# A change to a kernel

A Trainium2 kernel in raw Bass. Each change is traced through the code before it is run; then its result is given, and at the end why.

## The inputs

From the reference program:

~~~python
kernel_name = 'mk_flamingo_gated_d2_seqx_r4_d2bd43'
~~~

The reference program's inputs, by name, type and shape:

~~~text
x: float32 [128, 128, 256]
ctx_1024: float32 [128, 128, 256]
mask_BxSxS2_ik1: int32 [128, 128, 128]
g_xattn: float32 [2]
g_ffn: float32 [2]
L0_ffn_kernel: bfloat16 [256, 256]
L0_ffn_input_scale: float32 [1]
L0_ffn_kernel_scale: float32 [1]
L0_ffn_bias: bfloat16 [256]
L1_xattn_Wq: float32 [256, 256]
L1_xattn_bq: float32 [256]
L1_xattn_Wk: float32 [256, 256]
L1_xattn_bk: float32 [256]
L1_xattn_Wv: float32 [256, 256]
L1_xattn_bv: float32 [256]
L1_xattn_Wo: float32 [256, 256]
L1_xattn_bo: float32 [256]
L1_ffn_weight: float32 [256, 256]
L1_ffn_gamma: float32 [256]
L1_ffn_beta: float32 [256]
~~~

## The kernel

This version passes the check below. Parts that the changes do not touch are left out, as marked.

~~~python
from contextlib import ExitStack
import concourse.bass as bass
from concourse import mybir
FP32 = mybir.dt.float32
BF16 = mybir.dt.bfloat16
I32 = mybir.dt.int32
U32 = mybir.dt.uint32
ALU = mybir.AluOpType
ACT = mybir.ActivationFunctionType
AX = mybir.AxisListType
P = 128
D = 256
H = 16
DH = D // H
G = 4
HG = H // G
DC = D // P
VW = DH + 1
RING = 4
UNROLL = 2 * RING
EPS = 1e-5
SCALE = float(DH) ** -0.5
MASKED = -float(2 ** 100)
ROUND = 1.5 * 2.0 ** 23
# ... lines 25 to 29 left out
EXPONENT = 0x7F800000
QMAX = 127.0
THRESHOLD = 0.7
def build(nc, x, ctx, mask, g_xattn, g_ffn, f8_kernel, in_scale, kernel_scale, f8_bias,
          wq, bq, wk, bk, wv, bv, wo, bo, w_tern, gamma, beta, out):
    NB = x.shape[0]
    x_d = x.rearrange("b s d -> s b d")
    ctx_d = ctx.rearrange("b s d -> s b d")
    mask_d = mask.rearrange("b q k -> q b k")
    out_d = out.rearrange("b s d -> s b d")
    def rows(v):
        return v.rearrange("(a n) -> a n", a=1).partition_broadcast(P)
    stack = ExitStack()
    with stack:
        def sb(name, shape, dt):
            return stack.enter_context(nc.sbuf_tensor(name, shape, dt))
        def ps(name, shape, dt):
            return stack.enter_context(nc.psum_tensor(name, shape, dt))
        def sem(name):
            return stack.enter_context(nc.semaphore(name))
        X = sb("X", [P, NB * D], FP32)
        identf = sb("identf", [P, P], FP32)
        ident = sb("ident", [P, P], BF16)
        gate = sb("gate", [P, 4], FP32)
# ... lines 54 to 70 left out
        U = [sb(f"U{n}", [P, 4, P], FP32)[:, :, :] for n in range(RING)]
        UM = [sb(f"UM{n}", [P, 4, 2, P], FP32)[:, :, :, :] for n in range(RING)]
# ... lines 73 to 77 left out
        A_T_LAST = (NB - 14) // 2
        def a_t(p):
            return xn_flat if p % 2 == 1 and p <= A_T_LAST else spare[:, 0:2 * D]
        ctx_pair = [sb(f"ctx{n}", [P, 2, DC, P], FP32)[:, :, :, :] for n in range(RING // 2)]
        ctx_T = [ctx_pair[n // 2][:, n % 2] for n in range(RING)]
        a_ctx = [t.rearrange("p c t -> p (c t)") for t in ctx_T]
        a_xn = [sb(f"xn{n}", [P, D], FP32)[:, :] for n in range(2)]
        V = [sb(f"V{n}", [P, H, VW], FP32) for n in range(RING)]
# ... lines 86 to 89 left out
        mask_T = [t[:, 4 * P:5 * P] for t in sh_mask_T]
        attn_T = sb("attn_T", [P, G, P], FP32)
        st6 = sb("st6", [P, 6], FP32)
        st6f = sb("st6f", [P, 6], FP32)
        st6_b = [sb(f"st6_b{n}", [P, 12], FP32) for n in range(2)]
        nmax = sb("nmax", [P, H], FP32)
        rden = sb("rden", [P, H], FP32)
        attn = sb("attn", [P, D], FP32)
        ff_xy = sb("ff_xy", [P, 2, D], BF16)
        a_y = [sb(f"ff_y{n}", [P, 2, D], BF16)[:, :, :] for n in range(2)]
        n2 = [t.rearrange("p b n -> p (b n)").bitcast(FP32) for t in a_y]
        ff_t, ff_e = n2
        ff_qq = sb("ff_qq", [P, 2, D], BF16)
        ff_qT2 = sb("ff_qT2", [P, 2 * DC, P], BF16)
        cn_nT = ff_xy[:, :, :].rearrange("p c n -> p (c n)").bitcast(FP32).rearrange("p (c t) -> p c t", c=DC)
        mask_i = [sb(f"mask_i{n}", [P, P], I32)[:, :] for n in range(2)]
        mask_b = [sb(f"mask_b{n}", [P, P], BF16)[:, :] for n in range(RING)]
        heads_eo = sb("heads_eo", [P, 2], FP32)
        a_stat = sb("a_stat", [P, 2, 4, 2], FP32)
        a_rstd = sb("a_rstd", [P, 2, 4], FP32)
        a_shift = sb("a_shift", [P, 2, 4], FP32)
        a_var = sb("a_var", [P, 4], FP32)
        zero_col = sb("zero_col", [P, 1], FP32)
        a_nmax = sb("a_nmax", [P, 2, H], FP32)
        k_pair = [t.rearrange("p (c b) t -> p c b t", b=2) for t in U]
        kT = [k_pair[n // 2][:, :, n % 2, :] for n in range(UNROLL)]
        q_pair = [UM[3][:, n * DC:(n + 1) * DC, :, :] for n in range(2)]
        qT = [q_pair[n // 2][:, :, n % 2, :] for n in range(RING)]
        k_eo = [UM[2][:, n * DC:(n + 1) * DC, :, :] for n in range(2)]
        q_eo = [UM[n // 2][:, n % 2 * DC:(n % 2 + 1) * DC, :, :] for n in range(RING)]
        c_x = [a_probs[n // 2][:, n % 2 * HG:(n % 2 + 1) * HG, :].rearrange("p h t -> p (h t)") for n in range(RING)]
# ... lines 121 to 128 left out
        bank_t = [ps(f"bank_t{n}", [P, 512], FP32) for n in range(2)]
        bank_o = ps("bank_o", [P, 512], FP32)
        bank_m = ps("bank_m", [P, 512], FP32)
        bank_tb = [b[:, :].bitcast(BF16) for b in bank_t]
        bank_y = [b.rearrange("p h t -> p (h t)") for b in bank_max + bank_exp]
        bank_x = [b[:, :] for b in (*bank_t, bank_o, bank_m)]
        scratch = UM[0][:, :, :, :].rearrange("p c e t -> p (c e t)")
        scratch2 = UM[1][:, :, :, :].rearrange("p c e t -> p (c e t)")
        ones = a_probs[0][:, 0, :]
        bv_cols = attn_T[:, 0:DC, :]
        block = stack.enter_context(nc.Block())
        CONSTS = 19
        consts_in = sem("consts_in")
        weights_in = sem("weights_in")
        ident_made = sem("ident_made")
        gates_made = sem("gates_made")
        set_w_T = sem("set_w_T")
        set_w_out = sem("set_w_out")
        tern_sum = sem("tern_sum")
        tern_tot = sem("tern_tot")
        tern_made = sem("tern_made")
        bv_made = sem("bv_made")
        bv_out = sem("bv_out")
        setup_done = sem("setup_done")
        pass_end = sem("pass_end")
        pool_own = sem("pool_own")
        vec_own = sem("vec_own")
        x_in = [sem(f"x_in{n}") for n in range(UNROLL)]
        ctx_in = [sem(f"ctx_in{n}") for n in range(RING)]
        mask_in = [sem(f"mask_in{n}") for n in range(2)]
        ctx_T_out = [sem(f"ctx_T_out{n}") for n in range(RING)]
        sh_T_in = [sem(f"sh_T_in{n}") for n in range(2)]
        mask_T_in = [sem(f"mask_T_in{n}") for n in range(2)]
        a_stats = sem("a_stats")
        a_stats_got = sem("a_stats_got")
        a_norm = sem("a_norm")
        a_xn_made = sem("a_xn_made")
        a_in_Td = sem("a_in_Td")
        a_in_out = sem("a_in_out")
        a_masked = sem("a_masked")
        a_v_made = sem("a_v_made")
        a_max_scores = sem("a_max_scores")
        a_max_made = sem("a_max_made")
        a_shift_made = sem("a_shift_made")
        a_scores = sem("a_scores")
        a_probs_made = sem("a_probs_made")
        a_attn_made = sem("a_attn_made")
        a_attn_out = sem("a_attn_out")
        a_attn_back = sem("a_attn_back")
        a_attn_normed = sem("a_attn_normed")
        a_x_added = sem("a_x_added")
        a_fx_made = sem("a_fx_made")
        a_ff_scaled = sem("a_ff_scaled")
# ... lines 182 to 231 left out
        A_LO, A_HI = -7, NB + 9
        A_ALONE = NB - 1
        AB = A_ALONE + 7
        B_ALONE = A_HI - AB
        B_LO, B_HI = -7, NB + 8
        def step_of(run, i):
            run(i, i % UNROLL, lambda off: 0 <= i + off < NB)
        def both_passes(run_a, run_b, settle=lambda: None):
            for i in range(A_LO, A_ALONE):
# ... lines 241 to 248 left out
            for i in range(B_ALONE, B_HI):
                step_of(run_b, i)
                if i < 9 or i >= NB - 8:
                    settle()
        def steps_c(run, lo, hi):
            for i in range(lo, hi):
                run(i, i % RING, lambda off: 0 <= i + off < NB // 2)
        def xs(b):
            return X[:, b * D:(b + 1) * D]
        def xs2(b):
            return X[:, b * D:(b + 2) * D]
        x_view = X[:, :].rearrange("p (b n) -> p b n", n=D)
        def col(t, b):
            return t[:, b:b + 1]
        def x_landed(b):
            return x_in[b % UNROLL], 16 * (b // UNROLL + 1)
        def ctx_landed(b, again):
            return ctx_in[b % RING], 16 * (again * NB // RING + b // RING + 1)
        def sh_T_landed(b, again):
            return sh_T_in[b % 2], 16 * (again * NB // 2 + b // 2 + 1)
        def mask_T_landed(b):
            return mask_T_in[b % 2], 16 * (b // 2 + 1)
        def ctx_T_landed(b):
            return ctx_T_out[b % RING], 16 * (b // RING + 1)
        def upto(n):
            return min(max(n, 0), NB)
        def a_stats_by(i):
            return 2 * upto(i + 6) + 2 * upto(i - 2)
        def b_stats_by(i):
            return 2 * upto(i - 4) + 2 * upto(i + 8)
        def mask_landed(b):
            return mask_in[b % 2], 16 * (b // 2 + 1)
        @block.sync
        def _(sp):
            for tile, src in ((gate[:, 0:2], rows(g_xattn)), (gate[:, 2:4], rows(g_ffn)),
                              (scales[:, 0:1], rows(in_scale)), (scales[:, 1:2], rows(kernel_scale)),
                              (f8_bias_bc[:, :], rows(f8_bias)),
# ... lines 286 to 288 left out
                              *((t[:, c:c + 1], v[c % DC * P:(c % DC + 1) * P].rearrange("(p a) -> p a", a=1))
                                for t, c, v in ((gb_T[:, 0, :], 0, gamma), (gb_T[:, 0, :], 1, gamma),
                                                (gb_T[:, 1, :], 0, beta), (gb_T[:, 1, :], 1, beta),
                                                (bqk_T, 0, bq), (bqk_T, 1, bq), (bqk_T, 2, bk), (bqk_T, 3, bk),
                                                (bv_T, 0, bv), (bv_T, 1, bv)))):
                sp.dma_start(tile, src).then_inc(consts_in, 16)
            for n, w in enumerate((wq, wk, wv, wo, w_tern)):
                sp.dma_start(X[:, (NB - 10 + 2 * n) * D:(NB - 8 + 2 * n) * D].rearrange("p (c n) -> p c n", c=DC),
                             w.rearrange("(c p) n -> p c n", p=P)).then_inc(weights_in, 16)
            def step_a(i, k, live):
                if i == 13:
                    sp.wait_ge(tern_made, 1)
                if live(3):
                    if live(-1):
                        sp.wait_ge(a_v_made, i)
                    sp.dma_start(a_ctx[(k + 3) % RING], ctx_d[:, i + 3, :]).then_inc(ctx_in[(k + 3) % RING], 16)
                if live(7):
                    sp.dma_start(xs(i + 7), x_d[:, i + 7, :]).then_inc(x_in[(k + 7) % UNROLL], 16)
                if live(0):
                    sp.wait_ge(a_in_out, i + 1)
                    sp.dma_start(out_d[:, i, :], U[k % RING][:, DC:2 * DC, :].rearrange("p c t -> p (c t)"))\
                      .then_inc(ctx_T_out[k % RING], 16)
                    sp.wait_ge(a_shift_made, i + 1)
                    sp.dma_start(sh_T[k % 2].rearrange("p (b t) -> p b t", b=4), sh, transpose=True)\
                      .then_inc(sh_T_in[k % 2], 16)
            def step_b(i, k, live):
                if live(4):
                    if i < 0:
                        sp.wait_ge(a_v_made, NB + i + 1)
                        sp.wait_ge(*ctx_T_landed(NB + i))
                    else:
                        sp.wait_ge(b_v_proj, i + 1)
                    sp.dma_start(a_ctx[k % RING], out_d[:, i + 4, :]).then_inc(ctx_in[k % RING], 16)
                if live(3):
                    if live(1):
                        sp.wait_ge(b_mask_made, i + 2)
                    sp.dma_start(mask_i[(k + 1) % 2], mask_d[:, i + 3, :]).then_inc(mask_in[(k + 1) % 2], 16)
                if live(0):
                    sp.wait_ge(b_mask_made, i + 1)
                    if live(-2):
                        sp.wait_ge(b_exp_seeded, 2 * i - 2)
                    sp.dma_start(mask_T[k % 2], mask_b[k % RING], transpose=True).then_inc(mask_T_in[k % 2], 16)
                    sp.wait_ge(b_shift_made, i + 1)
                    if live(-2):
                        sp.wait_ge(b_scores, 2 * i - 2)
                    sp.dma_start(sh_T[k % 2].rearrange("p (b t) -> p b t", b=4), sh, transpose=True)\
                      .then_inc(sh_T_in[k % 2], 16)
            for i in range(A_LO, A_HI):
                step_of(step_a, i)
            for i in range(B_LO, B_HI):
                step_of(step_b, i)
            sp.drain().then_inc(pass_end, 1)
            sp.wait_ge(pass_end, 5)
            for i in range(NB // 2):
                sp.wait_ge(c_x_done, i + 1)
                sp.dma_start(out_d[:, 2 * i:2 * i + 2, :], x_view[:, 2 * i:2 * i + 2, :]).then_inc(stored[i % RING], 16)
            for n in range(RING):
                sp.wait_ge(stored[n], 16 * (NB // 2 // RING))
        @block.gpsimd
        def _(pool):
            own = [0]
            def mine(ins):
                own[0] += 1
                ins.then_inc(pool_own, 1)
            def settle():
                pool.wait_ge(pool_own, own[0])
            mine(nc.gpsimd.memset(ident[:, :], 0.0))
            mine(nc.gpsimd.memset(identf[:, :], 0.0))
            settle()
            for m in (ident, identf):
                nc.gpsimd.affine_select(out=m[:, :], in_=m[:, :], compare_op=ALU.not_equal, fill=1.0, base=0,
                                        pattern=[[-1, P]], channel_multiplier=1).then_inc(ident_made, 1)
            mine(nc.gpsimd.memset(eps_col[:, 0:1], EPS))
            mine(nc.gpsimd.memset(eps_col[:, 1:2], -0.5))
            mine(nc.gpsimd.memset(zero_col[:, :], 0.0))
            mine(nc.gpsimd.memset(sh, 0.0))
            mine(nc.gpsimd.memset(ones_b, 1.0))
            for v in V:
                mine(nc.gpsimd.memset(v[:, :, :], 1.0))
            settle()
            sh_v = sh.rearrange("p (b i r) -> p i b r", b=4, i=4)
            def top_of_shift(k2):
                top = a_nmax[:, k2, :].rearrange("p (i b) -> p i b", i=4)
                mine(nc.gpsimd.tensor_copy(sh_v[:, :, :, 0], top))
                settle()
                return nc.gpsimd.tensor_tensor(sh_v[:, :, :, 1], top, sh_v[:, :, :, 0], ALU.subtract)
            def step_a(i, k, live):
                odd = k % 2 == 1
                if odd and (live(3) or live(-5)):
                    s = k // 2 % 2
                    lo, hi = 0 if live(-5) else 2, 4 if live(3) else 2
                    pool.wait_ge(a_stats, a_stats_by(i - 1))
                    mine(nc.gpsimd.tensor_tensor(a_var[:, lo:hi], a_stat[:, s, lo:hi, 1],
                                                 eps_col[:, 0:1].broadcast_to([P, hi - lo]), ALU.add))
                    nc.gpsimd.tensor_tensor(a_shift[:, s, lo:hi], zero_col[:, 0:1].broadcast_to([P, hi - lo]),
                                            a_stat[:, s, lo:hi, 0], ALU.subtract).then_inc(a_stats_got, 1)
# ... lines 385 to 388 left out
                    nc.gpsimd.tensor_tensor(a_shift[:, s, lo:hi], a_shift[:, s, lo:hi], a_rstd[:, s, lo:hi], ALU.mult)\
                      .then_inc(a_norm, 1)
                if live(1):
                    s = (k + 1) % RING
                    pool.wait_ge(a_in_out, i + 2)
                    mine(nc.gpsimd.tensor_scalar(UM[s][:, :, 0, :], U[s][:, :, :], heads_eo[:, 0:1], 0.0,
                                                 ALU.mult, ALU.add))
                    nc.gpsimd.tensor_scalar(UM[s][:, :, 1, :], U[s][:, :, :], heads_eo[:, 1:2], 0.0,
                                            ALU.mult, ALU.add).then_inc(a_masked, 1)
                if live(-3):
                    pool.wait_ge(a_attn_normed, i - 2)
                    nc.gpsimd.tensor_tensor(xs(i - 3), xs(i - 3), attn[:, :], ALU.add).then_inc(a_x_added, 1)
                if live(1):
                    nc.gpsimd.tensor_scalar(V[s][:, :, 0:DH], a_ctx[s].rearrange("p (h d) -> p h d", d=DH),
                                            gate[:, 0:1], 0.0, ALU.mult, ALU.add).then_inc(a_v_made, 1)
                if live(0):
                    if live(-1):
                        pool.wait_ge(*sh_T_landed(i - 1, 0))
                    pool.wait_ge(a_max_made, 2 * i + 2)
                    top_of_shift(k % 2).then_inc(a_shift_made, 1)
                if odd and live(-7):
                    pool.wait_ge(a_grid_made, (i - 7) // 2 + 1)
                    grid_of = a_t((i - 7) // 2)
                    nc.gpsimd.tensor_tensor(grid_of, grid_of, a_e, ALU.add).then_inc(a_grid_added, 1)
            def step_b(i, k, live):
                odd = k % 2 == 1
                s = k // 2 % 2
                if odd and (live(5) or live(-7)):
                    lo, hi = 0 if live(-7) else 2, 4 if live(5) else 2
                    pool.wait_ge(b_stats, b_stats_by(i - 1))
                    mine(nc.gpsimd.tensor_tensor(a_var[:, lo:hi], a_stat[:, s, lo:hi, 1],
                                                 eps_col[:, 0:1].broadcast_to([P, hi - lo]), ALU.add))
                    nc.gpsimd.tensor_tensor(a_shift[:, s, lo:hi], zero_col[:, 0:1].broadcast_to([P, hi - lo]),
                                            a_stat[:, s, lo:hi, 0], ALU.subtract).then_inc(b_stats_got, 1)
                    settle()
                    mine(nc.gpsimd.tensor_tensor(a_rstd[:, s, lo:hi], a_var[:, lo:hi],
                                                 eps_col[:, 1:2].broadcast_to([P, hi - lo]), ALU.pow))
                    settle()
                    if live(-7):
                        mine(nc.gpsimd.tensor_tensor(rstd4[:, i - 7:i - 5], a_rstd[:, s, 0:2],
                                                     zero_col[:, 0:1].broadcast_to([P, 2]), ALU.add))
                        nc.gpsimd.tensor_tensor(shift4[:, i - 7:i - 5], a_shift[:, s, 0:2], a_rstd[:, s, 0:2],
                                                ALU.mult).then_inc(b_n2_ready, 1)
                    if live(5):
                        nc.gpsimd.tensor_tensor(a_shift[:, s, 2:4], a_shift[:, s, 2:4], a_rstd[:, s, 2:4], ALU.mult)\
                          .then_inc(b_n1_made, 1)
                if live(1):
                    if odd:
                        pool.wait_ge(b_qk_made, i + 3)
                    mine(nc.gpsimd.tensor_scalar(k_eo[(k + 1) % 2][:, :, 0, :], kT[(k + 1) % UNROLL], heads_eo[:, 0:1],
                                                 0.0, ALU.mult, ALU.add))
                    nc.gpsimd.tensor_scalar(k_eo[(k + 1) % 2][:, :, 1, :], kT[(k + 1) % UNROLL], heads_eo[:, 1:2], 0.0,
                                            ALU.mult, ALU.add).then_inc(b_masked, 1)
                if live(0):
                    for e in range(2):
                        mine(nc.gpsimd.tensor_scalar(q_eo[k % RING][:, :, e, :], qT[k % RING], heads_eo[:, e:e + 1], 0.0,
                                                     ALU.mult, ALU.add))
                    mine(nc.gpsimd.tensor_tensor(xs(i), xs(i), bo_bc[:, :], ALU.add))
                if live(-7):
                    pool.wait_ge(b_n2_made, i - 6)
                    mine(nc.gpsimd.tensor_tensor(n2[k % 2], n2[k % 2], gamma_bc[:, :], ALU.mult))
                    settle()
                    nc.gpsimd.tensor_tensor(n2[k % 2], n2[k % 2], beta_bc[:, :], ALU.add).then_inc(b_n2_scaled, 1)
                if live(0):
                    if live(-1):
                        pool.wait_ge(*sh_T_landed(i - 1, 1))
                    else:
                        pool.wait_ge(*sh_T_landed(NB - 1, 0))
                    pool.wait_ge(b_max_made, i + 1)
                    top_of_shift(k % 2).then_inc(b_shift_made, 1)
            both_passes(step_a, step_b, settle)
            pool.wait_ge(scale_in, 1)
            nc.gpsimd.partition_all_reduce(nmax[:, 1:2], nmax[:, 0:1], P, bass.bass_isa.ReduceOp.max)\
              .then_inc(scale_all, 1)
            pool.drain().then_inc(pass_end, 1)
            pool.wait_ge(pass_end, 5)
        @block.scalar
        def _(act):
            act.wait_ge(consts_in, 16 * CONSTS)
            nc.scalar.activation(gate[:, :], gate[:, :], ACT.Tanh).then_inc(gates_made, 1)
            for n in range(4):
                act.wait_ge(set_w_T, n + 1)
                nc.scalar.activation(wT[n][:, :, :].rearrange("p c n -> p (c n)"), bank_t[n % 2][:, :], ACT.Copy)\
                  .then_inc(set_w_out, 1)
            act.wait_ge(set_w_T, 5)
            nc.scalar.activation(tern[:, :, :].rearrange("p c n -> p (c n)"), bank_t[0][:, :], ACT.Copy)\
              .then_inc(tern_made, 1)
            def attn_copy():
                return nc.scalar.activation(attn_T[:, :, :].rearrange("p g t -> p (g t)"), bank_o[:, :], ACT.Copy)
            def exp_of(n):
                return nc.scalar.activation(a_probs[n], exp_pair[:, :, :, :].rearrange("p i h t -> p (i h) t"), ACT.Exp,
                                            scale=SCALE)
            def normed(dst, b, s, n):
                return nc.scalar.activation(dst, xs(b), ACT.Identity, bias=a_shift[:, s, n:n + 1],
                                            scale=a_rstd[:, s, n:n + 1])
            def step_a(i, k, live):
                odd = k % 2 == 1
                if odd and live(2):
                    normed(a_xn[1], i + 2, (k // 2 + 1) % 2, 3).then_inc(a_xn_made, 1)
                if not odd and live(-5):
                    normed(ff_xy[:, 1, :], i - 5, (k + 7) // 2 % 2, 1).then_inc(a_fx_made, 1)
                if live(-2):
                    act.wait_ge(a_scores, 2 * (i - 2) + 1)
                    exp_of(1).then_inc(a_probs_made, 1)
                if live(1):
                    if live(-3):
                        act.wait_ge(*ctx_T_landed(i - 3))
                    act.wait_ge(a_in_Td, i + 2)
                    nc.scalar.activation(U[(k + 1) % RING][:, :, :].rearrange("p c t -> p (c t)"), bank_t[0][:, :],
                                         ACT.Copy).then_inc(a_in_out, 1)
                if odd and live(-9):
                    if live(-13):
                        act.wait_ge(a_y_used, (i - 13) // 2 + 1)
                    act.wait_ge(a_fy_made, (i - 9) // 2 + 1)
                    nc.scalar.activation(a_y[(k + 7) // 2 % 2].rearrange("p b n -> p (b n)"), bank_m[:, :],
                                         ACT.Copy, scale=scales[:, 3:4]).then_inc(a_y_out, 1)
                if not odd and live(-6):
                    p = (i - 6) // 2
                    if p > A_T_LAST:
                        act.wait_ge(a_fq_made, p)
                    elif p >= 2:
                        act.wait_ge(a_fq_made, p - 1)
                    act.wait_ge(a_fx_made, p + 1)
                    nc.scalar.activation(a_t(p), ff_xy[:, :, :].rearrange("p b n -> p (b n)"), ACT.Copy,
                                         scale=scales[:, 2:3]).then_inc(a_ff_scaled, 1)
                if live(-2):
                    act.wait_ge(a_scores, 2 * (i - 2) + 2)
# ... lines 516 to 518 left out
                if odd and live(-5):
                    if live(-7):
                        act.wait_ge(a_ff_scaled, (i - 7) // 2 + 1)
                    normed(ff_xy[:, 0, :], i - 5, k // 2 % 2, 0)
                if not odd and live(2):
                    normed(a_xn[0], i + 2, (k // 2 + 1) % 2, 2).then_inc(a_xn_made, 1)
                if not odd and live(-8):
                    act.wait_ge(a_fq_Td, (i - 8) // 2 + 1)
                    nc.scalar.activation(ff_qT2[:, :, :].rearrange("p c t -> p (c t)"), bank_tb[1][:, 4 * P:8 * P],
                                         ACT.Copy, scale=F8_UP).then_inc(a_fq_out, 1)
                if live(-2):
                    act.wait_ge(a_attn_made, i - 1)
                    attn_copy().then_inc(a_attn_out, 1)
            def exp_seed(ring):
                return nc.scalar.activation(exp_pair[:, :, :, :].rearrange("p i h t -> p (i h) t"),
                                            mask_T[ring].rearrange("p (o t) -> p o t", o=1).broadcast_to([P, H // 2, P]),
                                            ACT.Copy)
            def step_b(i, k, live):
                odd = k % 2 == 1
                if live(5) and not live(4):
                    act.wait_ge(b_primed, 1)
                if live(-2):
                    act.wait_ge(b_scores, 2 * (i - 2) + 1)
                    exp_of(1).then_inc(b_probs_made, 1)
                if live(-2):
                    act.wait_ge(b_probs_made, 2 * (i - 2) + 1)
                    exp_seed(k % 2).then_inc(b_exp_seeded, 1)
                if not odd and live(4):
                    act.wait_ge(b_n1_made, (i + 4) // 2 + 1)
                    for n in range(2):
                        normed(a_xn[n], i + 4 + n, (k // 2 + 1) % 2, 2 + n).then_inc(b_xn_made, 1)
                if live(-7):
                    if odd:
                        act.wait_ge(b_n2_ready, (i - 7) // 2 + 1)
                    if live(-9):
                        act.wait_ge(b_n2_used, i - 8)
                    nc.scalar.activation(n2[k % 2], xs(i - 7), ACT.Identity, bias=col(shift4, i - 7),
                                         scale=col(rstd4, i - 7)).then_inc(b_n2_made, 1)
                if live(1):
                    act.wait_ge(b_v_proj, i + 2)
                    nc.scalar.activation(V[(k + 1) % RING][:, :, 0:DH],
                                         bank_m[:, 0:D].rearrange("p (h d) -> p h d", d=DH), ACT.Copy)\
                      .then_inc(b_v_out, 1)
                if live(-2):
                    act.wait_ge(b_scores, 2 * (i - 2) + 2)
                    exp_of(0).then_inc(b_probs_made, 1)
                if live(-3):
                    act.wait_ge(b_cn_Td, i - 2)
                    nc.scalar.activation(cn_nT.rearrange("p c t -> p (c t)"), bank_t[1][:, D:2 * D], ACT.Copy)\
                      .then_inc(b_cn_out, 1)
                if live(-1):
                    act.wait_ge(*mask_T_landed(i - 1))
                    if live(-2):
                        act.wait_ge(b_probs_made, 2 * (i - 2) + 2)
                    exp_seed((k + 1) % 2).then_inc(b_exp_seeded, 1)
                if live(4):
                    act.wait_ge(b_in_Td, i + 5)
                    nc.scalar.activation(xn_T[:, :, k % 2, :], bank_t[0][:, 0:D].rearrange("p (c t) -> p c t", c=DC),
                                         ACT.Copy).then_inc(b_in_out, 1)
                if live(-2):
                    act.wait_ge(b_attn_made, i - 1)
                    attn_copy().then_inc(b_attn_out, 1)
            both_passes(step_a, step_b)
            act.drain().then_inc(pass_end, 1)
            act.wait_ge(pass_end, 5)
            def step_c(i, k, live):
                if live(0):
                    act.wait_ge(c_Td, i + 1)
                    for c in range(DC):
                        last = nc.scalar.activation(c_f[k][:, c, :, :],
                                                    bank_x[k].rearrange("p (b c t) -> p c b t", b=2, c=DC)[:, c],
                                                    ACT.Identity, bias=gb_T[:, 1, c:c + 1], scale=gb_T[:, 0, c:c + 1])
                    last.then_inc(c_out, 1)
                if live(3):
                    nc.scalar.activation(c_x[(k + 3) % RING][:, 0:D], xs(2 * i + 6), ACT.Identity,
                                         bias=col(shift4, 2 * i + 6), scale=col(rstd4, 2 * i + 6))\
                      .then_inc(c_normed, 1)
            steps_c(step_c, -3, NB // 2)
        @block.vector
        def _(vec):
            own = [0]
            def mine(ins):
                own[0] += 1
                ins.then_inc(vec_own, 1)
                return own[0]
            def settle(n=None):
                vec.wait_ge(vec_own, own[0] if n is None else n)
            v = nc.vector
            a_stats_done, b_stats_done = [0], [0]
            def a_stat_of(ins):
                a_stats_done[0] += 1
                ins.then_inc(a_stats, 1)
                return a_stats_done[0]
            def edge():
                settle()
                vec.wait_ge(a_stats, a_stats_done[0])
                if b_stats_done[0]:
                    vec.wait_ge(b_stats, b_stats_done[0])
            def b_stat_of(ins):
                b_stats_done[0] += 1
                ins.then_inc(b_stats, 1)
                return b_stats_done[0]
            mine(v.memset(ones, 1.0))
            mine(v.memset(a_stat[:, :, :, :], 1.0))
            mine(v.memset(bank_o[:, :], 0.0))
            vec.wait_ge(consts_in, 16 * CONSTS)
            v.tensor_copy(bv_cols, bv_T[:, :].rearrange("p (c o) -> p c o", o=1).broadcast_to([P, DC, P]))\
             .then_inc(bv_made, 1)
            mine(v.reciprocal(scales[:, 2:3], scales[:, 0:1]))
            mine(v.reciprocal(inv_sk[:, :], scales[:, 1:2]))
            mine(v.tensor_tensor(scales[:, 3:4], scales[:, 0:1], scales[:, 1:2], ALU.mult))
            settle()
            mine(v.tensor_scalar(scales[:, 3:4], scales[:, 3:4], 1.0 / (F8_UP * F8_DOWN), None, ALU.mult))
            vec.wait_ge(ident_made, 2)
            eo = identf[:, :].rearrange("p (a e d) -> p a e d", e=2, d=DH)
            for e in range(2):
                mine(v.tensor_reduce(heads_eo[:, e:e + 1], eo[:, :, e, :], axis=AX.XY, op=ALU.max))
            def round_f8(dst, t, e):
                mine(v.tensor_scalar(e.bitcast(U32), t.bitcast(U32), EXPONENT, None, ALU.bitwise_and))
                settle()
                mine(v.tensor_scalar(e, e, F8_LEAST, F8_ROUND, ALU.max, ALU.mult))
                settle()
                mine(v.tensor_tensor(t, t, e, ALU.add))
                settle()
                return v.tensor_tensor(dst, t, e, ALU.subtract)
            for c in range(DC):
                mine(v.tensor_scalar(ff_t[:, :], f8_w[:, c, :], inv_sk[:, :], None, ALU.mult))
                settle()
                mine(round_f8(attn[:, :], ff_t[:, :], ff_e[:, :]))
                settle()
                mine(v.scalar_tensor_tensor(ff_e[:, :], attn[:, :], -1.0, attn[:, :], ALU.mult, ALU.max))
                settle()
                mine(v.tensor_scalar(ff_e[:, :], ff_e[:, :], F8_MOST, None, ALU.is_le))
# ... lines 652 to 654 left out
                settle()
                mine(v.scalar_tensor_tensor(f8_w[:, c, :], ff_t[:, :], 0.0, attn[:, :], ALU.mult, ALU.add))
                settle()
            vec.wait_ge(weights_in, 16 * 5)
            wt = X[:, (NB - 2) * D:NB * D]
            absw = scratch2[:, 2 * D:4 * D]
            mine(v.scalar_tensor_tensor(absw, wt, -1.0, wt, ALU.mult, ALU.max))
            settle()
            v.reduce_sum(nmax[:, 0:1], absw, AX.X).then_inc(tern_sum, 1)
            vec.wait_ge(tern_tot, 1)
            mine(v.tensor_scalar(nmax[:, 1:2], bank_m[:, 0:1], 1.0 / (D * D), THRESHOLD, ALU.mult, ALU.mult))
# ... lines 666 to 669 left out
            settle()
            mine(v.reduce_sum(nmax[:, 3:4], kept, AX.X))
            mine(v.tensor_tensor(kept, absw, kept, ALU.mult))
            settle()
            mine(v.reduce_sum(nmax[:, 4:5], kept, AX.X))
            mine(v.tensor_scalar(above, wt, nmax[:, 1:2], None, ALU.is_gt))
            mine(v.tensor_scalar(below, wt, nmax[:, 2:3], None, ALU.is_lt))
            settle()
            v.tensor_tensor(wt, above, below, ALU.subtract).then_inc(tern_sum, 1)
            vec.wait_ge(tern_tot, 2)
            mine(v.tensor_scalar(nmax[:, 5:6], bank_m[:, 1:2], 1.0, None, ALU.max))
            settle()
            mine(v.reciprocal(nmax[:, 6:7], nmax[:, 5:6]))
            settle()
            mine(v.tensor_tensor(alpha[:, :], bank_m[:, 2:3], nmax[:, 6:7], ALU.mult))
            vec.wait_ge(gates_made, 1)
            vec.wait_ge(bv_out, 1)
            mine(v.tensor_tensor(bo_bc[:, :], max_pair[:, 0, 0:2, :].rearrange("p h t -> p (h t)"), bo_bc[:, :], ALU.add))
            settle()
            mine(v.tensor_scalar(bo_bc[:, :], bo_bc[:, :], gate[:, 1:2], None, ALU.mult))
            settle()
            v.tensor_tensor(alpha[:, :], alpha[:, :], gate[:, 3:4], ALU.mult).then_inc(setup_done, 1)
            bank_oh = bank_o[:, :].rearrange("p (h c) -> p h c", h=H)
            def attn_scaled():
                return v.tensor_tensor(attn[:, :].rearrange("p (h d) -> p h d", d=DH), bank_oh[:, :, 0:DH],
                                       rden[:, :].rearrange("p (h o) -> p h o", o=1).broadcast_to([P, H, DH]),
                                       ALU.mult)
            def max_of(n, k2):
                return v.tensor_reduce(a_nmax[:, k2, n * H // 2:(n + 1) * H // 2],
                                       max_pair[:, :, :, :].rearrange("p i h t -> p (i h) t"), axis=AX.X,
                                       op=ALU.max, negate=True)
            def step_a(i, k, live):
                odd = k % 2 == 1
# ... lines 703 to 707 left out
                if live(-3):
                    vec.wait_ge(a_attn_back, i - 2)
                    n_rden = mine(v.reciprocal(rden[:, :], bank_oh[:, :, DH]))
                if live(5):
                    vec.wait_ge(*x_landed(i + 5))
                    n_bn = a_stat_of(v.bn_stats(st6[:, :], xs(i + 5)))
                if live(-3):
                    settle(n_rden)
                    attn_scaled().then_inc(a_attn_normed, 1)
                if odd and (live(5) or live(-3)) and (live(1) or live(-7)) and not live(0):
                    vec.wait_ge(a_stats_got, (i + 1) // 2 + 1)
                if live(5):
                    vec.wait_ge(a_stats, n_bn)
                    a_stat_of(v.bn_aggr(a_stat[:, s, 2 + n, :], st6[:, :]))
                if not odd and live(-8):
                    if live(-10) and not live(0):
                        vec.wait_ge(a_fq_Td, (i - 10) // 2 + 1)
# ... lines 725 to 742 left out
                if odd and live(-7):
                    settle(n_e)
                    v.tensor_scalar(a_e, a_e, F8_LEAST, F8_ROUND, ALU.max, ALU.mult).then_inc(a_grid_made, 1)
                if not odd and live(-10):
                    settle(n_y)
                    v.scalar_tensor_tensor(xs2(i - 10), y.rearrange("p b n -> p (b n)"), gate[:, 2:3],
                                           xs2(i - 10), ALU.mult, ALU.add).then_inc(a_y_used, 1)
                if live(-3):
                    vec.wait_ge(a_stats, n_bn)
                    a_stat_of(v.bn_aggr(a_stat[:, s, n, :], st6f[:, :]))
            def max_seed(ring):
                return v.tensor_copy(max_pair[:, :, :, :].rearrange("p i h t -> p (i h) t"),
                                     mask_b[ring].rearrange("p (o t) -> p o t", o=1).broadcast_to([P, H // 2, P]))
            def step_b(i, k, live):
                odd = k % 2 == 1
                s, n = (k + 1) // 2 % 2, (k + 1) % 2
                if live(5) and not live(4):
                    vec.wait_ge(b_primed, 1)
                if live(-4):
                    vec.wait_ge(b_y_made, i - 3)
                    v.scalar_tensor_tensor(xs(i - 4), bank_m[:, D:2 * D], gate[:, 1:2], xs(i - 4),
                                           ALU.mult, ALU.add).then_inc(b_y_added, 1)
                if live(-5):
                    vec.wait_ge(b_y_added, i - 4)
                    n_f = b_stat_of(v.bn_stats(st6_b[n][:, 6:12], xs(i - 5)))
                if live(7):
                    n_bn = b_stat_of(v.bn_stats(st6_b[n][:, 0:6], xs(i + 7)))
                if live(0):
                    vec.wait_ge(b_max_scores, 2 * i + 1)
                    n_max = mine(max_of(0, k % 2))
                    settle(n_max)
                    max_seed(k % RING).then_inc(b_max_seeded, 1)
                if live(-3):
                    vec.wait_ge(b_attn_back, i - 2)
                    mine(v.reciprocal(rden[:, :], bank_oh[:, :, DH]))
                    settle()
                    attn_scaled().then_inc(b_attn_normed, 1)
                if live(1):
                    vec.wait_ge(*mask_landed(i + 1))
                    v.tensor_scalar(mask_b[(k + 1) % RING], mask_i[(k + 1) % 2], 0.0, MASKED,
                                    ALU.is_equal, ALU.mult).then_inc(b_mask_made, 1)
                def biased(pair, part):
                    return v.tensor_tensor(pair.rearrange("p c b t -> p c (b t)"),
                                           bank_t[0][:, :].rearrange("p (c n) -> p c n", c=DC),
                                           bqk_T[:, part * DC:(part + 1) * DC].rearrange("p (c o) -> p c o", o=1)
                                           .broadcast_to([P, DC, 2 * P]), ALU.add)
                if odd and live(1) or not odd and live(2):
                    vec.wait_ge(b_qk_proj, i + 3)
                    (biased(k_pair[(k + 1) // 2 % RING], 1) if odd else biased(q_pair[(k + 2) // 2 % 2], 0))\
                        .then_inc(b_qk_made, 1)
                if odd and (live(7) or live(-5)) and (live(3) or live(-9)) and not live(0):
                    vec.wait_ge(b_stats_got, (i + 3) // 2 + 1)
                if live(-5):
                    vec.wait_ge(b_stats, n_f)
                    b_stat_of(v.bn_aggr(a_stat[:, s, n, :], st6_b[n][:, 6:12]))
                if live(7):
                    vec.wait_ge(b_stats, n_bn)
                    b_stat_of(v.bn_aggr(a_stat[:, s, 2 + n, :], st6_b[n][:, 0:6]))
                if live(-8):
                    vec.wait_ge(b_n2_scaled, i - 7)
                    v.tensor_reduce(col(absmax, i - 8), n2[(k + 1) % 2], axis=AX.X, op=ALU.max,
                                    apply_absolute_value=True).then_inc(b_n2_used, 1)
                if live(0):
                    vec.wait_ge(b_max_scores, 2 * i + 2)
                    max_of(1, k % 2).then_inc(b_max_made, 1)
                if live(1):
                    vec.wait_ge(b_mask_made, i + 2)
                    if live(0):
                        vec.wait_ge(b_max_made, i + 1)
                    max_seed((k + 1) % RING).then_inc(b_max_seeded, 1)
            both_passes(step_a, step_b, edge)
            vec.wait_ge(b_n2_used, NB)
            v.tensor_reduce(nmax[:, 0:1], absmax[:, :], axis=AX.X, op=ALU.max).then_inc(scale_in, 1)
            vec.wait_ge(scale_all, 1)
            mine(v.tensor_scalar(nmax[:, 2:3], nmax[:, 1:2], 1e-8, 1.0 / QMAX, ALU.max, ALU.mult))
# ... lines 818 to 827 left out
            def step_c(i, k, live):
                if live(0):
                    vec.wait_ge(c_out, i + 1)
                    v.tensor_scalar(c_qT[k].rearrange("p c b t -> p (c b t)"), c_f[k].rearrange("p c b t -> p (c b t)"),
                                    ROUND, ROUND, ALU.add, ALU.subtract).then_inc(c_q_made, 1)
                if live(-1):
                    vec.wait_ge(c_y_made, i)
                    v.scalar_tensor_tensor(xs2(2 * i - 2), bank_y[(k + 3) % RING],
                                           nmax[:, 4:5], xs2(2 * i - 2), ALU.mult, ALU.add).then_inc(c_x_done, 1)
                if live(3):
                    v.tensor_scalar(c_x[(k + 3) % RING][:, D:2 * D], xs(2 * i + 7), col(rstd4, 2 * i + 7),
                                    col(shift4, 2 * i + 7), ALU.mult, ALU.add).then_inc(c_normed_v, 1)
            steps_c(step_c, -3, NB // 2 + 1)
        @block.tensor
        def _(pe):
# ... lines 843 to 845 left out
            def weight_T(n):
                w = X[:, (NB - 10 + 2 * n) * D:(NB - 8 + 2 * n) * D]
                for ic in range(DC):
                    for oc in range(DC):
                        last = nc.tensor.transpose(
                            bank_t[n % 2][:, (ic * DC + oc) * P:(ic * DC + oc + 1) * P],
                            w[:, oc * D + ic * P:oc * D + (ic + 1) * P], identf[:, :])
                last.then_inc(set_w_T, 1)
# ... lines 854 to 869 left out
            def attn_transposes(ctx_of=None):
                for g in range(G):
                    if ctx_of is not None and g >= 2:
                        pe.wait_ge(*ctx_landed(ctx_of + g - 2, 1))
                    last = nc.tensor.transpose(bank_o[:, g * P:(g + 1) * P], attn_T[:, g, :], identf[:, :])
                return last
            def add_shift(n, ring, start, masked=0):
                for r in (2 * (1 - n), 2 * (1 - n) + 1):
                    if r == 3 and masked:
                        pe.wait_ge(a_masked, masked)
                    last = mm(exp_pair[:, r % 2, :, :], ones_b[32 * r:32 * r + 32, :],
                              sh_T[ring][32 * r:32 * r + 32, :], start=start, stop=False, skip_group_check=True)
                return last
            def max_mm(r, c, now, start):
                return mm(max_pair[:, r % 2, 2 * c:2 * c + 2, :], now[0][32 * r:32 * r + 32, c, :],
                          now[1][32 * r:32 * r + 32, c, :, :], start=start, stop=True, skip_group_check=True)
            def exp_mm(r, c, before):
                return mm(exp_pair[:, r % 2, 2 * c:2 * c + 2, :], before[0][32 * r:32 * r + 32, c, :],
                          before[1][32 * r:32 * r + 32, c, :, :], start=False, stop=True, skip_group_check=True)
            def weigh(k4, n, c, j):
                r, e = 2 * n + j // 2, j % 2
                return mm(bank_o[32 * j:32 * j + VW, (2 * c + n) * P:(2 * c + n + 1) * P],
                          V[k4][:, 8 * c + 2 * r + e, :], a_probs[n][:, r % 2 * HG + 2 * c + e, :],
                          start=True, stop=True)
# ... lines 894 to 918 left out
            def step_a(i, k, live):
                odd = k % 2 == 1
                fill_a(i, 0, k, live)
                if live(-3):
                    pe.wait_ge(a_attn_out, i - 2)
                    attn_transposes().then_inc(a_attn_back, 1)
                if live(1):
                    s = (k + 1) % RING
                    pe.wait_ge(a_xn_made, i + 2)
                    for n in range(DC):
                        nc.tensor.transpose(bank_t[0][:, n * P:(n + 1) * P], a_xn[(k + 1) % 2][:, n * P:(n + 1) * P],
                                            identf[:, :])
                    pe.wait_ge(*ctx_landed(i + 1, 0))
                    for n in range(DC):
                        last = nc.tensor.transpose(bank_t[0][:, (DC + n) * P:(DC + n + 1) * P],
                                                   a_ctx[s][:, n * P:(n + 1) * P], identf[:, :])
                    last.then_inc(a_in_Td, 1)
                if odd and live(-9):
                    pe.wait_ge(a_fq_out, (i - 9) // 2 + 1)
                    for b in range(2):
                        for c in range(DC):
                            last = mm(bank_m[:, b * D:(b + 1) * D], ff_qT2[:, DC * b + c, :], f8_w[:, c, :],
                                      start=c == 0, stop=c == DC - 1)
                    last.then_inc(a_fy_made, 1)
                fill_a(i, 1, k, live)
                if live(-2):
                    if live(-3):
                        pe.wait_ge(a_attn_normed, i - 2)
                    if not live(0):
                        pe.wait_ge(a_v_made, i - 1)
                if live(-2):
                    for c in range(DC):
                        for j in range(HG):
                            weigh((k + 2) % RING, 1, c, j)
                if not odd and live(-8):
                    pe.wait_ge(a_fq_made, (i - 8) // 2 + 1)
                    for n in range(2 * DC):
                        last = nc.tensor.transpose(bank_tb[1][:, (4 + n) * P:(5 + n) * P],
                                                   ff_qq[:, n // DC, n % DC * P:(n % DC + 1) * P], ident[:, :])
                    last.then_inc(a_fq_Td, 1)
                if live(-2):
                    pe.wait_ge(a_probs_made, 2 * (i - 2) + 2)
                    for c in range(DC):
                        for j in range(HG):
                            last = weigh((k + 2) % RING, 0, c, j)
                    last.then_inc(a_attn_made, 1)
            def fill_b(i, n, k, live):
                now = (qT[k % RING], k_eo[k % 2])
# ... lines 967 to 1005 left out
                def project_pair(w, src):
                    for n in range(DC):
                        for c in range(DC):
                            if n == 1 and c == 0 and live(-1):
                                pe.wait_ge(b_shift_made, i)
                            last = mm(bank_t[0][:, n * D:(n + 1) * D].rearrange("p (b t) -> p b t", b=2),
                                      w[:, c, n * P:(n + 1) * P], src(c), start=c == 0, stop=c == DC - 1)
                    last.then_inc(b_qk_proj, 1)
# ... lines 1014 to 1090 left out
INPUTS = ['x', 'ctx_1024', 'mask_BxSxS2_ik1', 'g_xattn', 'g_ffn', 'L0_ffn_kernel', 'L0_ffn_input_scale',
# ... lines 1092 to 1094 left out
def kernel(**inputs):
# ... lines 1096 to 1100 left out
    for name in INPUTS:
        a = np.ascontiguousarray(inputs[name])
        arrays[f"in_{name}"] = a
        args.append(nc.dram_tensor(f"in_{name}", a.shape, mybir.dt.from_np(a.dtype), kind="ExternalInput").ap())
    shape = arrays["in_x"].shape
    args.append(nc.dram_tensor("out_y", shape, FP32, kind="ExternalOutput").ap())
# ... lines 1107 to 1110 left out
~~~

## The check

Each version is built for the chip and then run in the instruction-level simulator with its race detector on. The run must end, and the outputs must be finite and agree with the reference within bounds. A version can fail by a data race, a semaphore race, a deadlock, NaN or inf, wrong values, a read of memory that it has not written, or a refusal by the build. The simulator fills memory that was never written with NaN and refuses most reads of bytes that still belong to an earlier tile. The race detector takes semaphore waits and drains, with what follows from them, as order. Queue order serves between TensorE's matmuls and transposes, except in the row-tile case below; on another engine it does not order a compute instruction's write after an earlier compute instruction's read, whatever the distance. It also counts as data races, when nothing orders them, two engines on one PSUM bank and 32-partition quadrant, reads included; two matmuls from different row tiles of one tiling mode into one bank and quadrant; and two Pool instructions in which different Q7 cores both read or both write the same 16 partitions, the cores being counted from each operand's start partition. A wait on an engine's compute instruction covers its earlier compute instructions. Most reads of SBUF or PSUM bytes last written under another tensor's name are refused, padding included.

## Change 1, to the kernel above

~~~diff
--- before.py
+++ after.py
@@ -105,6 +105,7 @@
         mask_i = [sb(f"mask_i{n}", [P, P], I32)[:, :] for n in range(2)]
         mask_b = [sb(f"mask_b{n}", [P, P], BF16)[:, :] for n in range(RING)]
         heads_eo = sb("heads_eo", [P, 2], FP32)
+        gate_rows = sb("gate_rows", [P, 2], FP32)
         a_stat = sb("a_stat", [P, 2, 4, 2], FP32)
         a_rstd = sb("a_rstd", [P, 2, 4], FP32)
         a_shift = sb("a_shift", [P, 2, 4], FP32)
@@ -155,6 +156,7 @@
         vec_own = sem("vec_own")
         x_in = [sem(f"x_in{n}") for n in range(UNROLL)]
         ctx_in = [sem(f"ctx_in{n}") for n in range(RING)]
+        V_in = [sem(f"V_in{n}") for n in range(RING)]
         mask_in = [sem(f"mask_in{n}") for n in range(2)]
         ctx_T_out = [sem(f"ctx_T_out{n}") for n in range(RING)]
         sh_T_in = [sem(f"sh_T_in{n}") for n in range(2)]
@@ -166,7 +168,6 @@
         a_in_Td = sem("a_in_Td")
         a_in_out = sem("a_in_out")
         a_masked = sem("a_masked")
-        a_v_made = sem("a_v_made")
         a_max_scores = sem("a_max_scores")
         a_max_made = sem("a_max_made")
         a_shift_made = sem("a_shift_made")
@@ -262,6 +263,8 @@
             return t[:, b:b + 1]
         def x_landed(b):
             return x_in[b % UNROLL], 16 * (b // UNROLL + 1)
+        def V_landed(b):
+            return V_in[b % RING], 16 * (b // RING + 1)
         def ctx_landed(b, again):
             return ctx_in[b % RING], 16 * (again * NB // RING + b // RING + 1)
         def sh_T_landed(b, again):
@@ -300,8 +303,13 @@
                     sp.wait_ge(tern_made, 1)
                 if live(3):
                     if live(-1):
-                        sp.wait_ge(a_v_made, i)
+                        sp.wait_ge(a_in_Td, i)
                     sp.dma_start(a_ctx[(k + 3) % RING], ctx_d[:, i + 3, :]).then_inc(ctx_in[(k + 3) % RING], 16)
+                if live(1):
+                    if live(-3):
+                        sp.wait_ge(a_attn_made, i - 2)
+                    sp.dma_start(V[(k + 1) % RING][:, :, 0:DH],
+                                 ctx_d[:, i + 1, :].rearrange("p (h d) -> p h d", d=DH)).then_inc(V_in[(k + 1) % RING], 16)
                 if live(7):
                     sp.dma_start(xs(i + 7), x_d[:, i + 7, :]).then_inc(x_in[(k + 7) % UNROLL], 16)
                 if live(0):
@@ -314,7 +322,7 @@
             def step_b(i, k, live):
                 if live(4):
                     if i < 0:
-                        sp.wait_ge(a_v_made, NB + i + 1)
+                        sp.wait_ge(a_in_Td, NB + i + 1)
                         sp.wait_ge(*ctx_T_landed(NB + i))
                     else:
                         sp.wait_ge(b_v_proj, i + 1)
@@ -398,9 +406,6 @@
                 if live(-3):
                     pool.wait_ge(a_attn_normed, i - 2)
                     nc.gpsimd.tensor_tensor(xs(i - 3), xs(i - 3), attn[:, :], ALU.add).then_inc(a_x_added, 1)
-                if live(1):
-                    nc.gpsimd.tensor_scalar(V[s][:, :, 0:DH], a_ctx[s].rearrange("p (h d) -> p h d", d=DH),
-                                            gate[:, 0:1], 0.0, ALU.mult, ALU.add).then_inc(a_v_made, 1)
                 if live(0):
                     if live(-1):
                         pool.wait_ge(*sh_T_landed(i - 1, 0))
@@ -473,8 +478,9 @@
             act.wait_ge(set_w_T, 5)
             nc.scalar.activation(tern[:, :, :].rearrange("p c n -> p (c n)"), bank_t[0][:, :], ACT.Copy)\
               .then_inc(tern_made, 1)
-            def attn_copy():
-                return nc.scalar.activation(attn_T[:, :, :].rearrange("p g t -> p (g t)"), bank_o[:, :], ACT.Copy)
+            def attn_copy(scale=1.0):
+                return nc.scalar.activation(attn_T[:, :, :].rearrange("p g t -> p (g t)"), bank_o[:, :], ACT.Copy,
+                                            scale=scale)
             def exp_of(n):
                 return nc.scalar.activation(a_probs[n], exp_pair[:, :, :, :].rearrange("p i h t -> p (i h) t"), ACT.Exp,
                                             scale=SCALE)
@@ -528,7 +534,7 @@
                                          ACT.Copy, scale=F8_UP).then_inc(a_fq_out, 1)
                 if live(-2):
                     act.wait_ge(a_attn_made, i - 1)
-                    attn_copy().then_inc(a_attn_out, 1)
+                    attn_copy(gate_rows[:, 1:2]).then_inc(a_attn_out, 1)
             def exp_seed(ring):
                 return nc.scalar.activation(exp_pair[:, :, :, :].rearrange("p i h t -> p (i h) t"),
                                             mask_T[ring].rearrange("p (o t) -> p o t", o=1).broadcast_to([P, H // 2, P]),
@@ -633,6 +639,8 @@
             eo = identf[:, :].rearrange("p (a e d) -> p a e d", e=2, d=DH)
             for e in range(2):
                 mine(v.tensor_reduce(heads_eo[:, e:e + 1], eo[:, :, e, :], axis=AX.XY, op=ALU.max))
+            mine(v.tensor_reduce(gate_rows[:, 0:1], identf[:, :].rearrange("p (a r) -> p a r", r=2 * DH)[:, :, DH],
+                                 axis=AX.X, op=ALU.max))
             def round_f8(dst, t, e):
                 mine(v.tensor_scalar(e.bitcast(U32), t.bitcast(U32), EXPONENT, None, ALU.bitwise_and))
                 settle()
@@ -683,6 +691,11 @@
             settle()
             mine(v.tensor_tensor(alpha[:, :], bank_m[:, 2:3], nmax[:, 6:7], ALU.mult))
             vec.wait_ge(gates_made, 1)
+            mine(v.tensor_scalar(gate_rows[:, 1:2], gate[:, 0:1], -1.0, 1.0, ALU.mult, ALU.add))
+            settle()
+            mine(v.tensor_tensor(gate_rows[:, 1:2], gate_rows[:, 1:2], gate_rows[:, 0:1], ALU.mult))
+            settle()
+            mine(v.tensor_tensor(gate_rows[:, 1:2], gate_rows[:, 1:2], gate[:, 0:1], ALU.add))
             vec.wait_ge(bv_out, 1)
             mine(v.tensor_tensor(bo_bc[:, :], max_pair[:, 0, 0:2, :].rearrange("p h t -> p (h t)"), bo_bc[:, :], ALU.add))
             settle()
@@ -944,11 +957,10 @@
                 if live(-2):
                     if live(-3):
                         pe.wait_ge(a_attn_normed, i - 2)
-                    if not live(0):
-                        pe.wait_ge(a_v_made, i - 1)
-                if live(-2):
                     for c in range(DC):
                         for j in range(HG):
+                            if c == 0 and j == 0:
+                                pe.wait_ge(*V_landed(i - 2))
                             weigh((k + 2) % RING, 1, c, j)
                 if not odd and live(-8):
                     pe.wait_ge(a_fq_made, (i - 8) // 2 + 1)
~~~

### Trace

1. The hunks in diff order.
 - `gate_rows` [P, 2] FP32 is added in SBUF, 8 bytes per partition.
 - `V_in[0..3]` semaphores are added and `a_v_made` is deleted.
 - `V_landed(b)` returns slot `b % 4` and value `16 * (b // 4 + 1)`.
 - SP `step_a`: the ctx slot wait becomes `a_in_Td >= i`, and a DMA from `ctx_d` into `V[(k + 1) % RING][:, :, 0:DH]` is added.
 - SP `step_b`: the `a_v_made` wait becomes `a_in_Td >= NB + i + 1`.
 - Pool `step_a` loses the gated write of V.
 - `attn_copy` takes a scale, and pass A passes `gate_rows[:, 1:2]`.
 - Vector setup builds column 0 from `identf`, then column 1 from the gate.
 - PE `step_a` drops its `a_v_made` wait and waits on `V_landed(i - 2)` before the first `weigh`.

2. Is the space and the semaphore count in question? `gate_rows` holds 8 bytes per partition. Semaphores rise by four and fall by one. The full totals cannot be formed from the printed lines, and the growth is small.

3. Does the ctx slot wait still protect `a_ctx`? At step i the DMA fills slot (i+3)%4, which last held block i-1. PE transposes block i-1 in step i-2 and `last.then_inc(a_in_Td, 1)` then makes the count i. At i=1 the wait is 1 and block 0 sits in slot 0, which is the slot block 4 takes. A middle trip, i=9, waits for 9, meaning block 8 in slot 0, and loads block 12 there. The Pool read of `a_ctx` is gone, so among the printed readers the PE transposes are what must be covered. In `step_b`, i=-4 waits for NB-3, meaning block NB-4 was transposed, and the following `ctx_T_landed(NB + i)` still protects the DRAM read. Both replacements hold.

4. Is the shape of the new DMA legal? The destination is [128, 16, 16] with a head stride of 17 floats, and the source is a [128, 256] row split as (h d) = [128, 16, 16]. Both are FP32, so SP needs no cast. The partition comes from dim 0. The last dim is a contiguous run of 64 bytes. With 128 partitions over 16 engines, each engine handles 8 x 16 = 128 such runs plus its completion, far below 65,535. It is legal.

5. Is reuse of a V slot ordered against PE reads? At step i the slot is (i+1)%4, previously block i-3. PE weighs block i-3 in step i-1, and `last.then_inc(a_attn_made, 1)` brings the count to i-2. SP waits for `a_attn_made >= i - 2` under `live(-3)`. At i=3 the wait is 1: block 0 finished and block 4 goes into V[0]. At i=NB-2 the wait is NB-4: block NB-5 is done and block NB-1 takes slot 3. The group n=1 `weigh` calls precede the counted n=0 ones on the same queue, so they are covered. Reuse is ordered from block 4 on.

6. Is the first use of each V slot ordered against its initial write? Pool writes the whole of each V tile:
 `for v in V: mine(nc.gpsimd.memset(v[:, :, :], 1.0))`
 This includes columns 0:DH, the ones the new DMA writes. Completion goes only to `pool_own`, which only Pool waits on. Formerly Pool itself overwrote the columns after its own `settle()`, so the order was on one engine with a wait. Now the second writer is a DMA issued by SP.

7. Run SP by hand from its start. It issues the constant DMAs, then the five weight DMAs, then the loop from `A_LO = -7`; the omitted lines 286 to 288 lie inside the constants tuple.
 - i=-7 to -4: only `live(7)` holds; x blocks 0 to 3, no wait.
 - i=-3, -2: `live(3)` holds and ctx blocks 0 and 1 are issued; `live(-1)` is false, so no wait.
 - i=-1: ctx block 2 is issued without a wait. `live(1)` holds for block 0 and `live(-3)` is false. The DMA to `V[0][:, :, 0:DH]` is issued, with no wait of any kind executed by SP.
 - i=0: ctx block 3 without a wait, then the DMA to `V[1][:, :, 0:DH]`. SP's first wait, `a_in_out >= 1`, comes later in this same trip.

8. Could something else order them? The DMA's completion increments `V_in[0]`, and among the printed lines only PE waits on that, so Pool never waits for the DMA before its memset. In the other direction SP has consumed no semaphore from which Pool's memset would follow. The weights and constants DMAs are issued and not waited for by SP. No omitted line stands between SP's block start and this issue except those inside the constant tuple. So the Pool memset and the DMA both write columns 0:16 of every head of V[0] with nothing between them, and V[1] likewise. If the memset came last, V[0] would also hold ones in place of ctx. This is an unordered write against a write on every schedule.

9. Are V[2] and V[3] affected? They are issued at i=1 and i=2, after waits on `a_in_out` and `a_shift_made`. Pool produces `a_shift_made` in its steps after its setup `settle()`, so they are covered. The fault concerns V[0] and V[1].

10. Are the gate values right? `identf` viewed as (a r) with r=32 and index 16 gives [P, 4]; its max is 1 on partitions 16, 48, 80 and 112. PE places head j at `bank_o[32 * j:32 * j + VW]`, so row 32j+16 is the sum of probabilities. Column 1 is (1-g)*mask+g: 1 there and g elsewhere. The denominator is left alone and the heads get the gate, as the old scaling of V did. The `settle()` calls separate the in-place operations. The last add is covered by the later settle before `setup_done`.

11. Does ACT read `gate_rows` after it is made? `a_attn_made` follows `a_probs_made`, which follows scores that use `sh_T`. SP made that after `a_shift_made`, which waits on the vector's `a_max_made`, issued after the setup settles. ACT Copy with a [P, 1] scale is already used with `scales[:, 3:4]`. This is ordered and legal.

12. Does the new SP wait form a cycle? SP step i needs PE step i-1, whose probabilities concern block i-3; its shift transpose was issued in SP step i-3. No cycle appears in the printed lines. Parts of `fill_a` are left out, so a leftover `a_v_made` there cannot be judged.

13. Weighing: values, shapes, slot reuse and the gate column hold up. The certain fault is the V[0] DMA at SP i=-1 against Pool's setup memset, repeated for V[1]. The forecast is a data race, reported before any value comparison matters.

Verdict before the run: it fails with a data race (chance of passing: 4 in 100).

### Result

The version failed with a data race.

~~~text
RaceCondition: Single-core race (core 0)
WRITE(V0) without proper synchronization with prior op WRITE(V0) which is Pool instruction #15, but this WRITE is only synchronized with Pool instructions through #4. The current op is SDMA packets on HWDGE queue of SP (qSPDynamicHW) engines 0,1,2,3,4,5,6,7,8,9,10,11,12,13,14,15 (#33 on engine 0).
Prior Instruction I-2649 :  PL Memset out=[dt.float32@V0_set:[[272, 128], [1, 272]]] mode=Const constant=1065353216  update:S[pool_own]++1
Current Instruction I-85 :  SP DMACopy out=[dt.float32@V0_set:[[272, 128], [17, 16], [1, 16]]] in=[dt.float32@in_ctx_1024_set:[[16, 2048], [1, 1], [1, 16]]] queue=qSPDynamicHW mode=Copy oob_is_err=True cce_op=AluOpType.bypass single_packet=False ant_dge_precooked=False  update:S[V_in0]+=16
~~~

## Trying a fix

Steps 6 to 8 found this: Pool #15, I-2649, is the V0 memset, and I-85 the SP DMA at i=-1, ordered only through Pool #4. The repair must make SP wait for all four V memsets, which bring `pool_own` to 7 + RING = 11; one wait before V[0] also covers V[1].

~~~diff
--- before.py
+++ after.py
@@ -307,4 +307,6 @@
                     sp.dma_start(a_ctx[(k + 3) % RING], ctx_d[:, i + 3, :]).then_inc(ctx_in[(k + 3) % RING], 16)
                 if live(1):
+                    if not live(0):
+                        sp.wait_ge(pool_own, 7 + RING)
                     if live(-3):
                         sp.wait_ge(a_attn_made, i - 2)
~~~

The wait runs once, at i=-1. The eleven memsets before Pool's setup settle are exactly the counted increments, and every later one follows that settle, so no semaphore race arises. Those memsets wait for no engine but Pool, so no cycle is added. PE receives the order of the ones column through `V_landed`. The remaining risk is an order that the deleted `a_v_made` gave to left-out lines, hidden until now; the printed chains look sound. Chance of passing: 85 in 100.

The patched version passed the check.

The run confirms that one wait for `pool_own` at 7 + RING orders the V[0] and V[1] DMAs after the setup memsets; the patched version was not run on a chip. It cures the fault and keeps the whole change. The "must" above is too strict: only the memsets of V[0] and V[1] lacked an order, since step 9 shows V[2] and V[3] ordered already; the count of 11 takes in all four. SP's later DMAs now also wait for Pool's setup memsets. The count 11 includes seven memsets outside V, so the literal 7 has to change if Pool's setup does.

## Why change 1 failed

The deciding rule is the checker's: outside TensorE's own matmuls and transposes, two writes of the same bytes need a semaphore wait or a drain between them, and queue order inside Pool or SP gives none across the two. The Trainium skill's architecture page calls the engines independent and unsynced access to one memory a real hazard.

Before the change Pool wrote these columns itself, after its own `settle()`. On a chip a late memset could put ones over ctx values (not run).

The trace in hindsight. The forecast was right. Steps 6 to 8 decided it, with the trip i=-1 for V[0].

Step 9 holds: V[2] and V[3] go out at i=1 and i=2, after SP's `a_shift_made` wait for 1 at i=0. The likely second race, on V[1] at i=0, is not in the message. The same wait at i=-1 covers it in the patched version, which passed.

Step 12 left open a leftover `a_v_made` in `fill_a`. The failing version was built and reached the simulator with that semaphore deleted, which speaks against one. Steps 11 and 12 lean partly on left-out lines. The pass of the patched version supports the gate column, slot reuse and absence of deadlock in the simulator.

To carry over. When the refill of a buffer moves from the engine that initialised it to a DMA on another queue, trace the first trips, where the reuse wait is skipped, and find a wait that covers the setup memset. That engine's own `settle()` orders nothing for the other queue.
